# Cross-attention followed by an expert-choice mixture-of-experts feed-forward layer

A Trainium2 kernel in raw Bass, and a series of changes to it. Each change is traced through the code, then its result is given.

The kernel queues steps for five engines through `put`, which records semaphore waits and one completion increment per step, and `emit` later writes each engine's queue out in order. Part one runs 32 attention groups (8 batches times 4 groups of 4 heads): scores and weighted sums on TensorE, exponentials on ScalarE, split remainders and divisions on VectorE, with PSUM banks handed out in rotation by `take_bank`. Side work such as projections, output tiles and routing is placed at fractional times and queued by `fill`, while `deferred` and `soon` hold steps that are queued a little later. Part two picks `K` tokens for each expert from the softmaxed routing logits, and part three gathers those rows, runs the two expert layers and adds the scaled results into `out`. Token lists such as `gen_free`, `hnT_free`, `v_free` and `x_in_free` order each reuse of a buffer after its last readers.

## The inputs

The reference program's inputs, by name, type and shape:

~~~text
x: float32 [8, 512, 512]
ctx_1024: float32 [8, 512, 512]
mask_BxS2_bf1: bool [8, 512]
L0_xattn_Wq: float32 [512, 512]
L0_xattn_bq: float32 [512]
L0_xattn_Wk: float32 [512, 512]
L0_xattn_bk: float32 [512]
L0_xattn_Wv: float32 [512, 512]
L0_xattn_bv: float32 [512]
L0_xattn_Wo: float32 [512, 512]
L0_xattn_bo: float32 [512]
L0_ffn_Ws: float32 [512, 8]
L0_ffn_bs: float32 [8]
L0_ffn_W1: float32 [8, 512, 2048]
L0_ffn_b1: float32 [8, 2048]
L0_ffn_W2: float32 [8, 2048, 512]
L0_ffn_b2: float32 [8, 512]
~~~

## The kernel

This version passes the check below. Parts that the changes do not touch are left out, as marked.

~~~python
from contextlib import ExitStack
import concourse.bass as bass
from concourse import mybir
F32 = mybir.dt.float32
F32R = mybir.dt.float32r
BF16 = mybir.dt.bfloat16
F16 = mybir.dt.float16
I32 = mybir.dt.int32
U8 = mybir.dt.uint8
ALU = mybir.AluOpType
ACT = mybir.ActivationFunctionType
AX = mybir.AxisListType
P = 128
QUAD = 32
BANK = 512
MASKED = 2.0 ** 100
class Sem:
    def __init__(self, ctx, nc, name):
        self.sem = ctx.enter_context(nc.semaphore(name))
        self.count = 0
class Queues:
    def __init__(self):
        self.steps = {"pe": [], "act": [], "dve": [], "pool": [], "sp": []}
    def put(self, engine, waits, run, done=None, by=1):
        if done is not None:
            done.count += by
        self.steps[engine].append((list(waits), run, done, by))
        return None if done is None else (done, done.count)
    def emit(self, engine, handle):
        reached = {}
        for waits, run, done, by in self.steps[engine]:
            for sem, value in waits:
                if reached.get(id(sem), 0) < value:
                    handle.wait_ge(sem.sem, value)
                    reached[id(sem)] = value
            last = run(handle)
            if done is not None:
                last.then_inc(done.sem, by)
def attention_moe_kernel(nc, x, ctx_in, mask, Wq, bq, Wk, bk, Wv, bv, Wo, bo,
                         Ws, bs, W1, b1, W2, b2, out, hn_rows, mask_rows):
    B, S, D = x.shape
    SK = ctx_in.shape[1]
    E = Ws.shape[1]
    F = W1.shape[2]
    DH = QUAD
    H = D // DH
    N = B * S
    K = N // E
    DC = D // P
    TB = S // P
    KT = SK // P
    NT = N // P
    HG = P // DH
    GB = H // HG
    NG = B * GB
    SCALE = float(DH) ** -0.5
    EPS = 1e-5
    ROW = hn_rows.shape[1]
# ... lines 59 to 64 left out
    with ExitStack() as top:
        def sem(name):
            return Sem(top, nc, name)
        def sb(scope, name, shape, dt=F32):
            return scope.enter_context(nc.sbuf_tensor(name, shape, dt))
        NGEN = 6
        ps_att = top.enter_context(nc.psum_tensor("ps_att", [P, BANK], F32))
        ps_den = top.enter_context(nc.psum_tensor("ps_den", [P, BANK], F32))
        ps_gen = [top.enter_context(nc.psum_tensor(f"ps_gen{i}", [P, BANK], F32)) for i in range(NGEN)]
# ... lines 74 to 84 left out
        deferred = []
        def flush():
            while deferred:
                deferred.pop(0)()
        gen_open = set()
        gen_late = set()
        def take_bank():
            i = next(k for k in gen_order if k not in gen_open)
            gen_order.remove(i)
            gen_order.append(i)
            if i in gen_late:
                flush()
            waits, gen_free[i] = gen_free[i], []
            return i, waits
        s_gen = sem("s_gen")
        s_ev_act = sem("s_ev_act")
        s_ev_dve = sem("s_ev_dve")
        def raw(ap):
            return ap.bitcast(F32)
        def three(psum, pairs, e):
            n = len(pairs)
            for i, ((wh, wl), (mh, ml)) in enumerate(pairs):
                e.matmul(psum, lhsT=wh, rhs=mh, start=(i == 0), stop=False)
                e.matmul(psum, lhsT=wh, rhs=ml, start=False, stop=False)
                last = e.matmul(psum, lhsT=wl, rhs=mh, start=False, stop=(i == n - 1))
            return last
# ... lines 111 to 114 left out
        with ExitStack() as p1:
# ... lines 116 to 127 left out
            NST = 3
            kst = [sb(p1, f"kst{i}", [P, HG, SK], F32R) for i in range(NST)]
            qst = [sb(p1, f"qst{i}", [P, HG, S], F32R) for i in range(NST)]
            ROW_MASK, ROWS_MAX, ROWS_ALL = 3 * DH, 3 * DH + 1, 3 * DH + 3
            v_sb = sb(p1, "v_sb", [P, KT, D])
            NP_ = 6
            p_ring = [sb(p1, f"p_ring{i}", [P, S]) for i in range(NP_)]
            NX = 4
# ... lines 136 to 160 left out
            def layernorm(src, dst, t_src, dst_free, then):
# ... lines 162 to 167 left out
                def normalise():
                    tn = put("dve", [t] + dst_free(), lambda e: e.tensor_scalar(
                        dst, src, mv[i][:, 0:1], rstd[i][:, 0:1], ALU.subtract, ALU.mult), s_norm)
                    ln_free[i] = [tn]
                    then(tn)
                deferred.append(normalise)
            def store_split(bank, dst, view, bias, t_full, waits, stored, lo_waits=()):
                if bias is None:
                    t_hi = put("act", [t_full] + waits, lambda e: e.activation(dst[0], view, ACT.Copy), s_ev_act)
                else:
                    t_hi = put("act", [t_full, t_bias] + waits, lambda e: e.activation(
                        dst[0], view, ACT.Identity, bias=bias), s_ev_act)
                def lo():
                    w = [t_full, t_hi, *lo_waits] + waits
                    if bias is None:
                        t_lo = put("dve", w, lambda e: e.tensor_tensor(dst[1], view, raw(dst[0]), ALU.subtract), s_ev_dve)
                    else:
                        t_lo = put("dve", w, lambda e: e.scalar_tensor_tensor(
                            dst[1], view, bias, raw(dst[0]), ALU.add, ALU.subtract), s_ev_dve)
                    gen_free[bank] = [t_hi, t_lo]
                    gen_late.discard(bank)
                    stored(t_hi, t_lo)
# ... lines 190 to 194 left out
            def load_tile(kind, b, t):
                engine, sems = ("sp", s_first_in) if b == 0 else ("pool", s_x_in)
                slot = x_turn[0] % NX
                x_turn[0] += 1
                src = (x_tok if kind == "x" else ctx_tok)[(b * TB + t) * P:(b * TB + t + 1) * P, :]
                tk = put(engine, x_in_free[slot], lambda e: e.dma_start(x_in[slot][:, :], src), sems[slot], 16)
                loaded[kind, b, t] = (slot, tk)
            def normalise_tile(b, t):
                slot, tk = loaded["x", b, t]
                layernorm(x_in[slot][:, :], x_in[slot][:, :], [tk], lambda: [],
                          lambda tn: loaded.update({("x", b, t): (slot, tn)}))
            def transpose_tile(kind, b, t):
                slot, tk = loaded[kind, b, t]
                dst = xT if kind == "x" else cT
                bank, free = take_bank()
                def run(e):
                    for c in range(DC):
                        last = e.transpose(ps_gen[bank][:, c * P:(c + 1) * P], x_in[slot][:, c * P:(c + 1) * P], ident[:, :])
                    return last
# ... lines 214 to 230 left out
            def split_weight(w, c, stage, t_in):
                t_hi = put("act", [t_in], lambda e: e.activation(w_hi[w][:, c, :], stage[:, :], ACT.Copy), s_w_hi)
                t_lo = put("dve", [t_in, t_hi], lambda e: e.tensor_tensor(
                    w_lo[w][:, c, :], stage[:, :], raw(w_hi[w][:, c, :]), ALU.subtract), s_w_lo)
                t_w[w] = [t_hi, t_lo]
                return [t_hi, t_lo]
            def load_weight(w, src):
                def chunk(c):
                    slot = staged[0] % NP_
                    staged[0] += 1
                    t_in = put("sp", stage_free[slot], lambda e: e.dma_start(
                        p_ring[slot][:, :], src[c * P:(c + 1) * P, :]), s_w_in[slot], 16)
                    def split():
                        stage_free[slot] = split_weight(w, c, p_ring[slot], t_in)
                    return split
                return [chunk(c) for c in range(DC)]
            def load_wo(c):
                slot = x_turn[0] % NX
                x_turn[0] += 1
                t_in = put("pool", x_in_free[slot], lambda e: e.dma_start(
                    x_in[slot][:, :], Wo[c * P:(c + 1) * P, :]), s_x_in[slot], 16)
                wo_steps.append(lambda: x_in_free.__setitem__(slot, split_weight("o", c, x_in[slot], t_in)))
# ... lines 253 to 302 left out
            def project_v(b, t):
                bank, free = take_bank()
                cols = slice(t * P, (t + 1) * P)
                tf = put("pe", free + t_tr["c", b] + t_w["v"], lambda e: three(
                    ps_gen[bank][:, :], [((cT[0][:, c, cols], cT[1][:, c, cols]),
                                          (w_hi["v"][:, c, :], w_lo["v"][:, c, :])) for c in range(DC)], e), s_gen)
                t_cT_read[:] = [tf]
                tv = put("act", [tf] + v_free, lambda e: e.activation(v_sb[:, t, :], ps_gen[bank][:, :], ACT.Copy), s_ev_act)
                gen_free[bank] = [tv]
                t_v[b] = tv
# ... lines 313 to 319 left out
            def project_qk(w, g):
# ... lines 321 to 326 left out
                def begin():
                    held["bank"], free = take_bank()
                    gen_open.add(held["bank"])
                    return free
                def finish(tf):
                    bank = held["bank"]
                    gen_open.discard(bank)
                    gen_order.remove(bank)
                    gen_order.append(bank)
                    (t_xT_read if w == "q" else t_cT_read)[:] = [tf]
                    n = ("q", "k").index(w) * DC + c4
                    store_split(bank, [qk[w, "hi"][:, :], qk[w, "lo"][:, :]], ps_gen[bank][:, :],
                                bias_cols[:, n:n + 1], tf, qk_free[w, "hi"], stack, qk_free[w, "lo"])
# ... lines 340 to 360 left out
                def part(i):
# ... lines 362 to 364 left out
                    psum = ps_gen[held["bank"]][:, :]
                    def run(e):
                        e.matmul(psum, lhsT=wh, rhs=mh, start=(i == 0), stop=False)
                        e.matmul(psum, lhsT=wh, rhs=ml, start=False, stop=False)
                        return e.matmul(psum, lhsT=wl, rhs=mh, start=False, stop=(i == DC - 1))
                    tiles = t_tr["x" if w == "q" else "c", b]
                    assert len(tiles) == 2 * TB
                    waits = free + tiles + t_w[w] if i == 0 else []
                    tf = put("pe", waits, run, s_gen)
                    if i == DC - 1:
                        finish(tf)
# ... lines 376 to 381 left out
            def row_max(g, h, t):
                bank, free = take_bank()
                ks, qs = kst[g % NST], qst[g % NST]
                tf = put("pe", free + t_stack["q", g] + t_stack["k", g] + [t_stack["mask", g]], lambda e: e.matmul(
                    ps_gen[bank][:, :], lhsT=qs[0:ROWS_MAX, h, t * P:(t + 1) * P], rhs=ks[0:ROWS_MAX, h, :],
                    start=True, stop=True), s_gen)
                col = h * TB + t
                tm = put("dve", [tf] + maxes_free, lambda e: e.reduce_max(maxes[:, col:col + 1], ps_gen[bank][:, :], AX.X), s_max)
                gen_free[bank] = [tm]
                last_max[0] = (tf, tm)
# ... lines 392 to 399 left out
                def lo():
                    t_lo = put("dve", [tt, t_hi] + nmax_free, lambda e: e.scalar_tensor_tensor(
                        nmax[1][:, :], view, -1.0, raw(nmax[0][:, :]), ALU.mult, ALU.subtract), s_ev_dve)
                    gen_free[bank] = [t_hi, t_lo]
                    gen_late.discard(bank)
                    sm = s_maxrow[g % NST]
                    for r in range(2):
                        row = ROWS_MAX + r
                        dst = qst[g % NST][row:row + 1, :, :].rearrange("p h (t n) -> p (h t) n", n=P)
                        put("pool", [t_hi, t_lo, tf], lambda e, r=r, dst=dst: e.dma_start(raw(dst), raw(nmax[r][:, :])), sm, 16)
                    nmax_free[:] = [(sm, sm.count)]
                    t_maxrow[g] = (sm, sm.count)
# ... lines 412 to 417 left out
            def scores(g, kt, h):
# ... lines 419 to 421 left out
                sc_turn[0] += 1
                ts = put("pe", free + [t_maxrow[g]], lambda e: e.matmul(
                    ps_gen[bank][:, :], lhsT=ks[0:ROWS_ALL, h, kt * P:(kt + 1) * P], rhs=qs[0:ROWS_ALL, h, :],
                    start=True, stop=True), s_st)
                if kt == KT - 1:
                    stack_free[g % NST] = [ts]
                b = g // GB
                te = put("act", [ts, t_keep] + p_free[slot], lambda e: e.activation(
                    p_ring[slot][:, :], ps_gen[bank][:, :], ACT.Exp, scale=keep_scale[:, b:b + 1]), s_exp)
                gen_free[bank] = [te]
                p_slot[g, kt, h] = (slot, te)
            att_free = []
            t_oT = {}
            oT_free = []
            s_nrm, s_oh, s_ol = sem("s_nrm"), sem("s_oh"), sem("s_ol")
            s_rd = sem("s_rd")
            soon = []
            nrm_free = [t_mask, t_bias, t_keep]
            def attend(g, kt, psum):
                b, c4 = divmod(g, GB)
                slots = [p_slot[g, kt, h] for h in range(HG)]
                def run(e):
                    for h in range(HG):
                        w = v_sb[:, kt, (c4 * HG + h) * DH:(c4 * HG + h + 1) * DH] if psum is ps_att else ones[:, :]
                        last = e.matmul(psum[h * DH:(h + 1) * DH, :], lhsT=w, rhs=p_ring[slots[h][0]][:, :],
                                        start=(kt == 0), stop=(kt == KT - 1))
                    return last
                ta = put("pe", [s[1] for s in slots] + [t_v[b], t_const] + (list(att_free) if kt == 0 else []), run, s_av)
                for s in slots:
                    p_free[s[0]] = [ta]
                if psum is ps_att:
                    return
                if kt < KT - 1:
                    return
                if c4 == GB - 1:
                    v_free[:] = [ta]
                tc = put("act", [ta] + nrm_free, lambda e: e.activation(rden[:, :], ps_den[:, :], ACT.Copy), s_nrm)
                ta = put("act", [ta] + nrm_free, lambda e: e.activation(att_n[:, :], ps_att[:, :], ACT.Copy), s_nrm)
                att_free[:] = [ta]
                tr = []
                def quarter(n):
                    c = slice(n * P, (n + 1) * P)
                    t = put("dve", [tc], lambda e: e.reciprocal(rden[:, c], rden[:, c]), s_rd)
                    tr[:] = [t]
                def divide():
                    tr[:] = [put("dve", [ta] + tr, lambda e: e.tensor_tensor(att_n[:, :], att_n[:, :], rden[:, :], ALU.mult), s_rd)]
                def split_output():
                    tn = tr[0]
                    bias = bias_cols[:, 2 * DC + c4:2 * DC + c4 + 1]
                    free = list(oT_free)
                    th = put("act", [tn, t_bias] + free, lambda e: e.activation(
                        oT[0][:, c4, :], att_n[:, :], ACT.Identity, bias=bias), s_oh)
                    def lo():
                        tl = put("dve", [tn, th] + free, lambda e: e.scalar_tensor_tensor(
                            oT[1][:, c4, :], att_n[:, :], bias, raw(oT[0][:, c4, :]), ALU.add, ALU.subtract), s_ol)
                        nrm_free[:] = [th, tl]
                        t_oT[b, c4] = [th, tl]
                    deferred.append(lo)
                soon.extend([lambda n=n: quarter(n) for n in range(S // P)] + [divide, lambda: None, split_output])
            s_x1 = sem("s_x1")
            t_hn = {}
            residual = {}
            def load_residual(b, t):
                rows = slice((b * TB + t) * P, (b * TB + t + 1) * P)
                xs = x_turn[0] % NX
                x_turn[0] += 1
                tr = put("pool", x_in_free[xs], lambda e: e.dma_start(x_in[xs][:, :], x_tok[rows, :]), s_x_in[xs], 16)
                residual[b, t] = (xs, tr)
            def add_bias(b, t):
                xs, tr = residual[b, t]
                tr = put("pool", [tr, t_bias_in], lambda e: e.tensor_tensor(x_in[xs][:, :], x_in[xs][:, :], bo_b[:, :], ALU.add), s_x1)
                residual[b, t] = (xs, tr)
            held_out = {}
            def output_sum(b, t, chunks):
                if chunks[0] == 0:
                    held_out[b, t] = take_bank()
                    gen_open.add(held_out[b, t][0])
                bank, free = held_out[b, t]
                cols = slice(t * P, (t + 1) * P)
                def run(e):
                    for c in chunks:
                        oh, ol = oT[0][:, c, cols], oT[1][:, c, cols]
                        wh, wl = w_hi["o"][:, c, :], w_lo["o"][:, c, :]
                        e.matmul(ps_gen[bank][:, :], lhsT=oh, rhs=wh, start=(c == 0), stop=False)
                        e.matmul(ps_gen[bank][:, :], lhsT=oh, rhs=wl, start=False, stop=False)
                        last = e.matmul(ps_gen[bank][:, :], lhsT=ol, rhs=wh, start=False, stop=(c == GB - 1))
                    return last
                return put("pe", free + t_oT[b, chunks[-1]] + t_w["o"], run, s_gen)
            def output_tile(b, t, chunks=tuple(range(GB))):
                n = b * TB + t
                rows = slice(n * P, (n + 1) * P)
                xs, tr = residual[b, t]
                x1 = x_in[xs]
                tf = output_sum(b, t, chunks)
                bank, _ = held_out[b, t]
                gen_open.discard(bank)
                oT_free[:] = [tf]
                t1 = put("dve", [tf, tr], lambda e: e.tensor_tensor(
                    x1[:, :], ps_gen[bank][:, :], x1[:, :], ALU.add), s_ev_dve)
                gen_free[bank] = [t1]
                ts = put("sp", [t1], lambda e: e.dma_start(out_tok[rows, :], x1[:, :]), s_x1_store, 16)
                def store_row(th):
                    tsh = put("sp", [th], lambda e: e.dma_start(hn_rows[rows, 0:D], x1[:, :]), s_hn_store, 16)
                    t_hn[n] = (xs, th, tsh)
                layernorm(x1[:, :], x1[:, :], [t1], lambda: [ts], store_row)
            s_hnT, s_lg = sem("s_hnT"), sem("s_lg")
            hnT_free, held_lg = [], {}
            held_hnT = {}
            def hnT_of(n):
                return hnT if n < NT - TB else v_sb[:, n - (NT - TB), :].rearrange("p (c t) -> p c t", c=DC)
            def route_tile(b, t):
                n = b * TB + t
                slot, th, tsh = t_hn[n]
                bank, free = take_bank()
                def run(e):
                    for c in range(DC):
                        last = e.transpose(ps_gen[bank][:, c * P:(c + 1) * P], x_in[slot][:, c * P:(c + 1) * P], ident[:, :])
                    return last
                tf = put("pe", free + [th], run, s_gen)
                x_in_free[slot] = [tf, tsh]
                own = hnT_of(n)
                tc = put("act", [tf] + (hnT_free if own is hnT else v_free), lambda e: e.activation(
                    own[:, :, :], ps_gen[bank][:, :].rearrange("p (c t) -> p c t", c=DC), ACT.Copy), s_ev_act)
                gen_free[bank] = [tc]
                held_hnT[n] = tc
            def logits_tile(b, t):
                n = b * TB + t
                bank, free = take_bank()
                own = hnT_of(n)
                def run(e):
                    for c in range(DC):
                        last = e.matmul(ps_gen[bank][c * QUAD:(c + 1) * QUAD, 0:P], lhsT=ws_sb[:, c, :], rhs=own[:, c, :],
                                        start=True, stop=True)
                    return last
                tf = put("pe", free + [held_hnT[n], t_bias_in, t_ws0], run, s_gen)
                lgT = own[:, 0, :]
                held_lg[n] = put("act", [tf], lambda e: e.activation(
                    lgT, ps_gen[bank][:, 0:P], ACT.Copy), s_ev_act)
                gen_free[bank] = [held_lg[n]]
            def logits_back(b, t):
                n = b * TB + t
                bank, free = take_bank()
                tf = put("pe", free + [held_lg[n]], lambda e: e.transpose(ps_gen[bank][:, 0:P], hnT_of(n)[:, 0, :], ident[:, :]), s_gen)
                hnT_free[:] = [tf]
                parts = ps_gen[bank][:, 0:P].rearrange("p (c w) -> p w c", w=QUAD)[:, 0:E, :]
                ts = put("dve", [tf], lambda e: e.reduce_sum(probs[:, n, :], parts, AX.X), s_ev_dve)
                gen_free[bank] = [ts]
                tl = put("dve", [ts], lambda e: e.tensor_tensor(probs[:, n, :], probs[:, n, :], bs_b[:, :], ALU.add), s_lg)
                if t == TB - 1:
                    softmax_rows(b, tl)
            def softmax_rows(b, t):
                v = probs[:, b * TB:(b + 1) * TB, :]
                def wide(a):
                    return a[:, :].rearrange("p (t a) -> p t a", a=1).to_broadcast([P, TB, E])
                t = put("dve", [t], lambda e: e.reduce_max(rt_max[:, :], v, AX.X), s_lg)
                t = put("dve", [t], lambda e: e.tensor_tensor(v, v, wide(rt_max), ALU.subtract), s_lg)
                t = put("act", [t], lambda e: e.activation(v, v, ACT.Exp), s_hnT)
                t = put("dve", [t], lambda e: e.reduce_sum(rt_sum[:, :], v, AX.X), s_lg)
                t = put("dve", [t], lambda e: e.reciprocal(rt_sum[:, :], rt_sum[:, :]), s_lg)
                t = put("dve", [t], lambda e: e.tensor_tensor(v, v, wide(rt_sum), ALU.mult), s_lg)
                rows = hn_rows[b * S:(b + 1) * S, D:D + E].rearrange("(t p) e -> p t e", p=P)
                put("sp", [t], lambda e: e.dma_start(rows, v), s_probs_store, 16)
                return t
            GAPS = 5 * KT
            places = []
            def place(a, b, steps):
                for k, step in enumerate(steps):
                    places.append((a + (b - a) * (k + 0.5) / len(steps), step))
            def each(f, *args):
                return [lambda t=t: f(*args, t) for t in range(TB)]
            for i in range(2, NG):
                k_at, q_at = {2: ((0.0, 0.13), (0.3, 0.45)), 0: ((0.0, 0.14), (0.26, 0.42))}.get(i % GB, ((0.03, 0.22), (0.23, 0.42)))
                place(i - 2 + k_at[0], i - 2 + k_at[1], project_qk("k", i))
                place(i - 2 + q_at[0], i - 2 + q_at[1], project_qk("q", i))
            for i in range(1, NG):
                place(i - 1 + (0.0 if i % GB == 0 else -0.1), i - 1 + 0.68, [lambda h=h, t=t, i=i: row_max(i, h, t) for h in range(HG) for t in range(TB)])
                place(i - 1 + 0.71, i - 1 + 0.74, [lambda i=i: max_rows(i)])
            for b in range(B):
                i = b * GB
                place(i + 0.13, i + 0.28, each(project_v, b))
                if b > 0:
# ... lines 603 to 607 left out
            for b in range(B - 1):
                at = (b + 1) * GB + 0.5
                for step, shift in ((load_residual, -0.24), (add_bias, -0.12), (output_tile, 0.0), (route_tile, 0.15),
                                    (logits_tile, 0.21), (logits_back, 0.27)):
                    place(at + shift, at + shift + 0.52, each(step, b))
            place(0.0, 0.3, [lambda c=c: load_wo(c) for c in range(DC)])
            place(0.4, 0.85, [lambda c=c: wo_steps[c]() for c in range(DC)])
            places.sort(key=lambda p: p[0])
            for step in project_qk("k", 0) + project_qk("q", 0) + project_qk("k", 1) + project_qk("q", 1) :
                step()
                flush()
            wv_steps = load_weight("v", Wv)
            for h in range(HG):
# ... lines 621 to 623 left out
            max_rows(0)
            flush()
            def fill(time):
                flush()
                if soon:
                    soon.pop(0)()
                while places and places[0][0] < time:
                    places.pop(0)[1]()
            for i in range(NG):
                for kt in range(KT):
                    before = (i, kt - 1) if kt else (i - 1, KT - 1)
                    time = [i + (5 * kt + n) / GAPS for n in range(1, 6)]
                    scores(i, kt, 0)
                    scores(i, kt, 1)
                    fill(time[0])
                    if before[0] >= 0:
                        attend(*before, ps_att)
                    fill(time[1])
                    if before[0] >= 0:
                        attend(*before, ps_den)
                    scores(i, kt, 2)
                    fill(time[2])
                    scores(i, kt, 3)
                    fill(time[3])
                    fill(time[4])
                flush()
            flush()
            for t in range(TB):
                load_residual(B - 1, t)
            for t in range(TB):
                add_bias(B - 1, t)
            attend(NG - 1, KT - 1, ps_att)
            attend(NG - 1, KT - 1, ps_den)
            for t in range(TB):
                output_sum(B - 1, t, tuple(range(GB - 1)))
            while soon:
                soon.pop(0)()
            flush()
            for t in range(TB):
                output_tile(B - 1, t, (GB - 1,))
                if t > 0:
                    route_tile(B - 1, t - 1)
                flush()
            route_tile(B - 1, TB - 1)
            for f in (logits_tile, logits_back):
                for t in range(TB):
                    f(B - 1, t)
            t_probs = (s_lg, s_lg.count)
            t_x1_all = [(s_x1_store, s_x1_store.count)]
            t_hn_all = [(s, s.count) for s in (s_hn_store, s_probs_store)]
            t_part1 = [(s, s.count) for s in (s_gen, s_st, s_av, s_ev_act, s_ev_dve, s_exp, s_oh, s_ol, s_nrm, s_rd,
                                              s_norm, s_hnT, s_lg, s_x1)] + t_x1_all + t_hn_all
        gate_stack = top
        idx = sb(gate_stack, "idx", [P, E, K // P], I32)
        HALF = E // 2
        A_N, B_N = QUAD, K // QUAD
        with ExitStack() as p2:
            s_go = sem("s_go")
            pT = sb(p2, "pT", [P, 2 * P])
            expert_of = sb(p2, "expert_of", [P, E])
            same = sb(p2, "same", [P, P], BF16)
            tri = sb(p2, "tri", [P, P], BF16)
            ones_h = sb(p2, "ones_h", [P, P], BF16)
            ones_f = sb(p2, "ones_f", [P, P])
            junk = sb(p2, "junk", [P, 2 * P], BF16)
            cnt = sb(p2, "cnt", [P, 1], F32)
            cnt_h = sb(p2, "cnt_h", [P, 1], BF16)
# ... lines 691 to 694 left out
            thr_b = sb(p2, "thr_b", [P, E])
            marks = sb(p2, "marks", [P, 2, NT, E], BF16)
            tot = [sb(p2, f"tot{i}", [P, 2, NT, E]) for i in range(2)]
            first = sb(p2, "first", [P, 2, NT, E])
            slot_f = sb(p2, "slot_f", [P, NT, E])
            slot_e = sb(p2, "slot_e", [P, NT, E])
            slot_i = sb(p2, "slot_i", [P, NT, E], I32)
            sa = sb(p2, "sa", [P, NT, E], I32)
            sbb = sb(p2, "sbb", [P, NT, E], I32)
            sa_h = sb(p2, "sa_h", [P, NT, E], F16)
            sb_h = sb(p2, "sb_h", [P, NT, E], F16)
            iota = sb(p2, "iota", [P, QUAD], F16)
            tok = sb(p2, "tok", [P, NT], F16)
            hot_a = sb(p2, "hot_a", [P, NT * E, A_N], F16)
            hot_b = sb(p2, "hot_b", [P, NT * E, B_N], F16)
            s_c2, s_sel, s_cnt, s_tot2 = sem("s_c2"), sem("s_sel"), sem("s_cnt"), sem("s_tot2")
            def dve(waits, run):
                return put("dve", waits, run, s_sel)
            TOK0 = N // 2
            put("pool", t_part1, lambda e: e.iota(iota[:, :], pattern=[[1, QUAD]], base=0, channel_multiplier=0,
                                                  allow_small_or_imprecise_dtypes=True), s_c2)
            put("pool", [(s_c2, s_c2.count)], lambda e: e.iota(tok[:, :], pattern=[[P, NT]], base=-TOK0, channel_multiplier=1,
                                             allow_small_or_imprecise_dtypes=True), s_c2)
            put("pool", [(s_c2, s_c2.count)], lambda e: e.memset(ones_h[:, :], 1.0), s_c2)
# ... lines 719 to 722 left out
            t_c2 = (s_c2, s_c2.count)
            t = dve(t_part1, lambda e: e.reduce_max(expert_of[:, :], ident[:, :].rearrange("p (t e) -> p e t", e=E), AX.X))
            t_same = dve([t], lambda e: e.tensor_copy(
                same[:, :].rearrange("p (t e) -> p t e", e=E),
                expert_of[:, :].rearrange("p (a e) -> p a e", a=1).to_broadcast([P, P // E, E])))
            t_thr0 = dve([], lambda e: e.memset(thr[:, :], 0))
            bank, free = take_bank()
            def run(e):
                for r in range(2):
                    last = e.transpose(ps_gen[bank][:, r * P:(r + 1) * P],
                                       probs[:, r * 16:(r + 1) * 16, :].rearrange("p t e -> p (t e)"), ident[:, :])
                return last
# ... lines 735 to 779 left out
            def spread(a, n):
                return a[:, :, :].rearrange("p t e -> p (t e)").rearrange("p (c a) -> p c a", a=1).to_broadcast([P, NT * E, n])
            def count(n):
                return iota[:, 0:n].rearrange("p (a n) -> p a n", a=1).to_broadcast([P, NT * E, n])
# ... lines 784 to 789 left out
            for hf in range(2):
                psum = ps_gen[hf]
                def run(e, hf=hf, psum=psum):
                    for n in range(NT):
                        c = slice(n * E + hf * HALF, n * E + (hf + 1) * HALF)
                        last = e.matmul(psum[:, 0:HALF * B_N], lhsT=hot_a[:, c, :].rearrange("p e a -> p (e a)"),
                                        rhs=hot_b[:, c, :].rearrange("p e b -> p (e b)"), start=(n == 0), stop=(n == NT - 1))
                    return last
# ... lines 798 to 803 left out
        FB = 2 * P
        NPIECE = F // FB
        NF = F // P
        TT = K // P
        with ExitStack() as p3:
            NR, NS = 3, 3
# ... lines 810 to 843 left out
            def load_piece(n):
                ex, j = pieces[n]
                r = n % NR
                w1v = W1[ex, :, j * FB:(j + 1) * FB].rearrange("(c p) f -> p c f", p=P)
                w2v = W2[ex, j * FB:(j + 1) * FB, :].rearrange("(c p) d -> p c d", p=P)
                ta = put("sp", raw_free[r], lambda e: e.dma_start(w1_raw[r][:, :, :], w1v), s_w1_in[r], 16)
                tb = put("sp", raw_free[r], lambda e: e.dma_start(w2_raw[r][:, :, :], w2v), s_w2_in[r], 16)
                t_in[n] = (ta, tb)
            def split_piece(n):
                r, s = n % NR, n % NS
                got = []
                for k, (rw, sp_) in enumerate(((w1_raw[r], w1s[s]), (w2_raw[r], w2s[s]))):
                    th = put("dve", [t_in[n][k]] + split_free[s][k] + t_part2, lambda e, rw=rw, sp_=sp_: e.tensor_copy(
                        sp_[0][:, :, :], rw[:, :, :]), s_split)
                    tl = put("dve", [th], lambda e, rw=rw, sp_=sp_: e.tensor_tensor(
                        sp_[1][:, :, :], rw[:, :, :], raw(sp_[0][:, :, :]), ALU.subtract), s_split)
                    got.append(tl)
                raw_free[r] = [tl]
                t_sp[n] = got
            rows_free = [[] for _ in range(2 * TT)]
            t_rows = {}
            def gather(ex):
                for tt in range(TT):
                    slot = (ex % 2) * TT + tt
                    t_rows[ex, tt] = put("pool", rows_free[slot] + [t_idx] + t_hn_all + t_part2, lambda e, slot=slot, tt=tt: e.indirect_dma_start(
                        rows[slot][:, :], None, hn_rows[:, :], bass.IndirectOffsetOnAxis(ap=idx[:, ex, tt:tt + 1], axis=0)), s_rows[slot], 16)
            hT_free = [[], []]
            t_hT = {}
            def transpose_rows(ex, tt):
                slot = (ex % 2) * TT + tt
                k = tt % 2
                psum = ps_tr[k]
                def run(e):
                    for c in range(DC):
                        last = e.transpose(psum[:, c * P:(c + 1) * P], rows[slot][:, c * P:(c + 1) * P], ident[:, :])
                    return last
                tf = put("pe", tr_free[k] + [t_rows[ex, tt]] + t_part2, run, s_gen)
                view = psum[:, :].rearrange("p (c t) -> p c t", c=DC)
                dst = [d[:, :, tt * P:(tt + 1) * P] for d in hT[ex % 2]]
                th = put("act", [tf] + hT_free[ex % 2], lambda e: e.activation(dst[0], view, ACT.Copy), s_ev_act)
                tl = put("dve", [tf, th] + hT_free[ex % 2], lambda e: e.tensor_tensor(dst[1], view, raw(dst[0]), ALU.subtract), s_ev_dve)
                tr_free[k] = [th, tl]
                t_hT[ex] = [th, tl]
            s_gfree = [[], []]
            t_gel = {}
            def up(ex, j):
                n = ex * NPIECE + j // 2
                w = w1s[n % NS]
                col = slice((j % 2) * P, (j % 2 + 1) * P)
                k = j % 2
                hh = hT[ex % 2]
                tf = put("pe", up_free[k] + [t_sp[n][0]] + t_hT[ex], lambda e: three(
                    ps_up[k][:, :], [((w[0][:, c, col], w[1][:, c, col]), (hh[0][:, c, :], hh[1][:, c, :])) for c in range(DC)], e), s_up)
                if j % 2:
                    split_free[n % NS][0] = [tf]
                if j == NF - 1:
                    hT_free[ex % 2] = [tf]
                bias = b1_cols[:, ex * NF + j:ex * NF + j + 1]
                tg = put("act", [tf, t_b1] + s_gfree[k], lambda e: e.activation(
                    gel[k][:, :], ps_up[k][:, :], ACT.Gelu_apprx_tanh, bias=bias), s_gelu)
                th = put("act", [tf, t_b1] + s_gfree[k], lambda e: e.activation(
                    gel_s[k][0][:, :], ps_up[k][:, :], ACT.Gelu_apprx_tanh, bias=bias), s_gelu)
                up_free[k] = [th]
                tl = put("dve", [th], lambda e: e.tensor_tensor(
                    gel_s[k][1][:, :], gel[k][:, :], raw(gel_s[k][0][:, :]), ALU.subtract), s_gel_lo)
                t_gel[ex, j] = [th, tl]
            def down(ex, j):
                n = ex * NPIECE + j // 2
                w = w2s[n % NS]
                k = j % 2
                def run(e):
                    for tt in range(TT):
                        c = slice(tt * P, (tt + 1) * P)
                        gh, gl = gel_s[k][0][:, c], gel_s[k][1][:, c]
                        wh, wl = w[0][:, j % 2, :], w[1][:, j % 2, :]
                        e.matmul(ps_y[tt], lhsT=gh, rhs=wh, start=(j == 0), stop=False)
                        e.matmul(ps_y[tt], lhsT=gh, rhs=wl, start=False, stop=False)
                        last = e.matmul(ps_y[tt], lhsT=gl, rhs=wh, start=False, stop=(j == NF - 1))
                    return last
                waits = [w for f in y_free for w in f] if j == 0 else []
                tf = put("pe", waits + t_gel[ex, j] + [t_sp[n][1]], run, s_down)
                s_gfree[k] = [tf]
                if j % 2:
                    split_free[n % NS][1] = [tf]
                return tf
            b2_free = [[], []]
            y_sb_free = [[] for _ in range(TT)]
            y_out_free = [[] for _ in range(TT)]
            t_b2 = {}
            def load_b2(ex):
                k = ex % 2
                t_b2[ex] = put("sp", b2_free[k] + t_part2 + t_part1, lambda e: e.dma_start(
                    b2_b[k][:, :], b2[ex:ex + 1, :].to_broadcast([P, D])), s_b2[k], 16)
            t_added = [list(t_x1_all)]
            def finish(ex, tf):
                k = ex % 2
                before = t_added[0]
                mine = []
                for tt in range(TT):
                    slot = k * TT + tt
                    ty = put("dve", [tf, t_b2[ex]] + y_sb_free[tt], lambda e, tt=tt: e.tensor_tensor(
                        y_sb[tt][:, :], ps_y[tt], b2_b[k][:, :], ALU.add), s_yb)
                    y_free[tt] = [ty]
                    to = put("act", [ty] + y_out_free[tt], lambda e, tt=tt, slot=slot: e.activation(
                        y_out[tt][:, :], y_sb[tt][:, :], ACT.Copy, scale=rows[slot][:, D + ex:D + ex + 1]), s_y)
                    y_sb_free[tt] = [to]
                    rows_free[slot] = [to]
                    ta = put("pool", [to] + before, lambda e, tt=tt: e.indirect_dma_start(
                        out_tok, bass.IndirectOffsetOnAxis(ap=idx[:, ex, tt:tt + 1], axis=0),
                        y_out[tt][:, :], None, compute_op=ALU.add), s_add[tt], 16)
                    y_out_free[tt] = [ta]
                    mine.append(ta)
# ... lines 956 to 963 left out
            split_piece(0)
            for tt in range(TT):
                transpose_rows(0, tt)
            split_piece(1)
            gather(1)
            load_b2(1)
            order = [(ex, j) for ex in range(E) for j in range(NF)]
            up(0, 0)
            for i, (ex, j) in enumerate(order):
# ... lines 973 to 991 left out
            def _(e):
                q.emit("sp", e)
            @block.gpsimd
            def _(e):
                q.emit("pool", e)
            @block.scalar
            def _(e):
                q.emit("act", e)
            @block.vector
            def _(e):
                q.emit("dve", e)
            @block.tensor
            def _(e):
                q.emit("pe", e)
_INS = ['x', 'ctx_1024', 'mask_BxS2_bf1', 'L0_xattn_Wq', 'L0_xattn_bq', 'L0_xattn_Wk', 'L0_xattn_bk', 'L0_xattn_Wv',
        'L0_xattn_bv', 'L0_xattn_Wo', 'L0_xattn_bo', 'L0_ffn_Ws', 'L0_ffn_bs', 'L0_ffn_W1', 'L0_ffn_b1', 'L0_ffn_W2',
        'L0_ffn_b2']
def kernel(**inputs):
# ... lines 1010 to 1014 left out
    for name in _INS:
        a = np.ascontiguousarray(inputs[name])
        arrays[f"in_{name}"] = a
        args.append(nc.dram_tensor(f"in_{name}", a.shape, mybir.dt.from_np(a.dtype), kind="ExternalInput").ap())
    b, s, d = inputs['x'].shape
    e = inputs['L0_ffn_Ws'].shape[1]
    out = nc.dram_tensor("out_x", (b, s, d), F32, kind="ExternalOutput").ap()
    hn_rows = nc.dram_tensor("hn_rows", (b * s, d + e), F32, kind="Internal").ap()
    mask_rows = nc.dram_tensor("mask_rows", inputs['mask_BxS2_bf1'].shape, F32R, kind="Internal").ap()
# ... lines 1024 to 1027 left out
~~~

## The check

Each version is built for the chip and then run in the instruction-level simulator with its race detector on. The run must end, and the outputs must be finite and agree with the reference within bounds. A version can fail by a data race (a PSUM bank conflict among them), a semaphore race, a deadlock, NaN or inf, wrong values, a read of memory that it has not written, or a refusal by the build. The simulator fills memory that was never written with NaN and refuses most reads of bytes that still belong to an earlier tile.

## Change 1, to the kernel above

~~~diff
--- before.py
+++ after.py
@@ -911,8 +911,8 @@
                 n = ex * NPIECE + j // 2
                 w = w2s[n % NS]
                 k = j % 2
-                def run(e):
-                    for tt in range(TT):
+                def run(e, tiles=range(TT)):
+                    for tt in tiles:
                         c = slice(tt * P, (tt + 1) * P)
                         gh, gl = gel_s[k][0][:, c], gel_s[k][1][:, c]
                         wh, wl = w[0][:, j % 2, :], w[1][:, j % 2, :]
@@ -920,8 +920,10 @@
                         e.matmul(ps_y[tt], lhsT=gh, rhs=wl, start=False, stop=False)
                         last = e.matmul(ps_y[tt], lhsT=gl, rhs=wh, start=False, stop=(j == NF - 1))
                     return last
-                waits = [w for f in y_free for w in f] if j == 0 else []
-                tf = put("pe", waits + t_gel[ex, j] + [t_sp[n][1]], run, s_down)
+                groups = [[tt] for tt in range(TT)] if j in (0, NF - 1) else [range(TT)]
+                tf = [put("pe", (y_free[g[0]] if j == 0 else []) + t_gel[ex, j] + [t_sp[n][1]],
+                          lambda e, g=g: run(e, g), s_down) for g in groups]
+                done, tf = tf, tf[-1]
                 s_gfree[k] = [tf]
                 if j % 2:
                     split_free[n % NS][1] = [tf]
~~~

The change splits the matmuls of `down` into one queued step per row tile for the first and last `j`, and lets each first step wait only on its own tile's `y_free`. Two things are to be checked: whether each `ps_y[tt]` lies in a bank apart from the tiles still being read, and whether the last step's `s_down` count covers every row tile for the waits built on `tf`.

Each matmul into `ps_y[tt]` writes `D` = 512 fp32 columns, which is 2048 bytes per partition. The Trainium skill, "PSUM — Partial Sum Buffer", gives a bank 2 KiB and a matmul output at most one bank, so each `ps_y[tt]` fills a bank. All four sums stay open from j = 0 to `NF - 1`, so they occupy four banks. In `finish`, the VectorE add that reads `ps_y[tt]` sets `y_free[tt] = [ty]`, and the first step for tile tt has that list among its waits. A matmul into tile 0 may run beside the add that reads tile 1, in another bank, and its `start` clears bits of its own bank only.

For j = 0 and `NF - 1`, `put` raises `s_down.count` four times, and `tf[-1]` carries the highest count. The same page states that matmuls complete in program order, so that count implies all four tiles. `s_gfree[k]`, `split_free` and the returned `tf` all use it. `NF` is even, so the last j also takes the `j % 2` branch. Every reuse waits for all four tiles.

Verdict: it passes the check.

Result: the version passed the check.

## Change 2, to the kernel above

~~~diff
--- before.py
+++ after.py
@@ -475,7 +475,7 @@
                         tl = put("dve", [tn, th] + free, lambda e: e.scalar_tensor_tensor(
                             oT[1][:, c4, :], att_n[:, :], bias, raw(oT[0][:, c4, :]), ALU.add, ALU.subtract), s_ol)
                         nrm_free[:] = [th, tl]
-                        t_oT[b, c4] = [th, tl]
+                        t_oT[b] = [th, tl]
                     deferred.append(lo)
                 soon.extend([lambda n=n: quarter(n) for n in range(S // P)] + [divide, lambda: None, split_output])
             s_x1 = sem("s_x1")
@@ -491,30 +491,19 @@
                 xs, tr = residual[b, t]
                 tr = put("pool", [tr, t_bias_in], lambda e: e.tensor_tensor(x_in[xs][:, :], x_in[xs][:, :], bo_b[:, :], ALU.add), s_x1)
                 residual[b, t] = (xs, tr)
-            held_out = {}
-            def output_sum(b, t, chunks):
-                if chunks[0] == 0:
-                    held_out[b, t] = take_bank()
-                    gen_open.add(held_out[b, t][0])
-                bank, free = held_out[b, t]
-                cols = slice(t * P, (t + 1) * P)
-                def run(e):
-                    for c in chunks:
-                        oh, ol = oT[0][:, c, cols], oT[1][:, c, cols]
-                        wh, wl = w_hi["o"][:, c, :], w_lo["o"][:, c, :]
-                        e.matmul(ps_gen[bank][:, :], lhsT=oh, rhs=wh, start=(c == 0), stop=False)
-                        e.matmul(ps_gen[bank][:, :], lhsT=oh, rhs=wl, start=False, stop=False)
-                        last = e.matmul(ps_gen[bank][:, :], lhsT=ol, rhs=wh, start=False, stop=(c == GB - 1))
-                    return last
-                return put("pe", free + t_oT[b, chunks[-1]] + t_w["o"], run, s_gen)
-            def output_tile(b, t, chunks=tuple(range(GB))):
+            def output_tile(b, t):
+                while soon:
+                    soon.pop(0)()
+                flush()
                 n = b * TB + t
                 rows = slice(n * P, (n + 1) * P)
                 xs, tr = residual[b, t]
                 x1 = x_in[xs]
-                tf = output_sum(b, t, chunks)
-                bank, _ = held_out[b, t]
-                gen_open.discard(bank)
+                bank, free = take_bank()
+                cols = slice(t * P, (t + 1) * P)
+                tf = put("pe", free + t_oT[b] + t_w["o"], lambda e: three(
+                    ps_gen[bank][:, :], [((oT[0][:, c, cols], oT[1][:, c, cols]),
+                                          (w_hi["o"][:, c, :], w_lo["o"][:, c, :])) for c in range(GB)], e), s_gen)
                 oT_free[:] = [tf]
                 t1 = put("dve", [tf, tr], lambda e: e.tensor_tensor(
                     x1[:, :], ps_gen[bank][:, :], x1[:, :], ALU.add), s_ev_dve)
@@ -527,8 +516,6 @@
             s_hnT, s_lg = sem("s_hnT"), sem("s_lg")
             hnT_free, held_lg = [], {}
             held_hnT = {}
-            def hnT_of(n):
-                return hnT if n < NT - TB else v_sb[:, n - (NT - TB), :].rearrange("p (c t) -> p c t", c=DC)
             def route_tile(b, t):
                 n = b * TB + t
                 slot, th, tsh = t_hn[n]
@@ -539,29 +526,27 @@
                     return last
                 tf = put("pe", free + [th], run, s_gen)
                 x_in_free[slot] = [tf, tsh]
-                own = hnT_of(n)
-                tc = put("act", [tf] + (hnT_free if own is hnT else v_free), lambda e: e.activation(
-                    own[:, :, :], ps_gen[bank][:, :].rearrange("p (c t) -> p c t", c=DC), ACT.Copy), s_ev_act)
+                tc = put("act", [tf] + hnT_free, lambda e: e.activation(
+                    hnT[:, :, :], ps_gen[bank][:, :].rearrange("p (c t) -> p c t", c=DC), ACT.Copy), s_ev_act)
                 gen_free[bank] = [tc]
                 held_hnT[n] = tc
             def logits_tile(b, t):
                 n = b * TB + t
                 bank, free = take_bank()
-                own = hnT_of(n)
                 def run(e):
                     for c in range(DC):
-                        last = e.matmul(ps_gen[bank][c * QUAD:(c + 1) * QUAD, 0:P], lhsT=ws_sb[:, c, :], rhs=own[:, c, :],
+                        last = e.matmul(ps_gen[bank][c * QUAD:(c + 1) * QUAD, 0:P], lhsT=ws_sb[:, c, :], rhs=hnT[:, c, :],
                                         start=True, stop=True)
                     return last
                 tf = put("pe", free + [held_hnT[n], t_bias_in, t_ws0], run, s_gen)
-                lgT = own[:, 0, :]
+                lgT = hnT[:, 0, :]
                 held_lg[n] = put("act", [tf], lambda e: e.activation(
                     lgT, ps_gen[bank][:, 0:P], ACT.Copy), s_ev_act)
                 gen_free[bank] = [held_lg[n]]
             def logits_back(b, t):
                 n = b * TB + t
                 bank, free = take_bank()
-                tf = put("pe", free + [held_lg[n]], lambda e: e.transpose(ps_gen[bank][:, 0:P], hnT_of(n)[:, 0, :], ident[:, :]), s_gen)
+                tf = put("pe", free + [held_lg[n]], lambda e: e.transpose(ps_gen[bank][:, 0:P], hnT[:, 0, :], ident[:, :]), s_gen)
                 hnT_free[:] = [tf]
                 parts = ps_gen[bank][:, 0:P].rearrange("p (c w) -> p w c", w=QUAD)[:, 0:E, :]
                 ts = put("dve", [tf], lambda e: e.reduce_sum(probs[:, n, :], parts, AX.X), s_ev_dve)
@@ -647,26 +632,21 @@
                     fill(time[3])
                     fill(time[4])
                 flush()
-            flush()
-            for t in range(TB):
-                load_residual(B - 1, t)
-            for t in range(TB):
-                add_bias(B - 1, t)
             attend(NG - 1, KT - 1, ps_att)
             attend(NG - 1, KT - 1, ps_den)
-            for t in range(TB):
-                output_sum(B - 1, t, tuple(range(GB - 1)))
             while soon:
                 soon.pop(0)()
             flush()
+            for t in range(2):
+                load_residual(B - 1, t)
+                add_bias(B - 1, t)
             for t in range(TB):
-                output_tile(B - 1, t, (GB - 1,))
-                if t > 0:
-                    route_tile(B - 1, t - 1)
+                if t + 2 < TB:
+                    load_residual(B - 1, t + 2)
+                    add_bias(B - 1, t + 2)
+                output_tile(B - 1, t)
                 flush()
-            route_tile(B - 1, TB - 1)
-            for f in (logits_tile, logits_back):
-                for t in range(TB):
+                for f in (route_tile, logits_tile, logits_back):
                     f(B - 1, t)
             t_probs = (s_lg, s_lg.count)
             t_x1_all = [(s_x1_store, s_x1_store.count)]
~~~

The change sums each output tile in one step after draining `soon`, keys `t_oT` by batch alone, keeps all routing in `hnT`, and runs the last batch tile by tile. Two things are to be checked: whether `t_oT[b]` covers every chunk of `oT` when `output_tile` queues its matmuls, and whether each tile's reads of `hnT` precede the next `route_tile` write.

`split_output` queues one `s_oh` step per group and `lo` one `s_ol` step, and c4 = 3 writes `t_oT[b]` last. With four groups per batch its counts are 4(b + 1), so waiting on them needs the steps of c4 = 0 to 2 as well. For b below 7, the `ps_den` call of `attend` for c4 = 3 comes in kt = 0 of group (b + 1)·4, and the first `output_tile` is placed at offset 0.565 of that group. Its `while soon:` and `flush()` leave nothing pending. The tail drains both before its loop too.

For one tile, the `logits_tile` matmuls read `hnT`, the copy into `lgT` waits on their `tf`, and the `logits_back` transpose waits on `held_lg[n]`. `hnT_free` names that transpose, so it covers every access to the tile. Placed offsets are 0.715 for routing, 0.775 for logits and 0.835 for the transpose, each plus 0.13t, so the next routing step, at 0.845 + 0.13t, is queued after `hnT_free` is set. The tail runs the three functions in turn per tile. Each `route_tile` write therefore waits for the previous tile's last read.

Verdict: it passes the check.

Result: the version passed the check.

## Change 3, on top of change 2

~~~diff
--- before.py
+++ after.py
@@ -491,10 +491,23 @@
                 xs, tr = residual[b, t]
                 tr = put("pool", [tr, t_bias_in], lambda e: e.tensor_tensor(x_in[xs][:, :], x_in[xs][:, :], bo_b[:, :], ALU.add), s_x1)
                 residual[b, t] = (xs, tr)
-            def output_tile(b, t):
-                while soon:
-                    soon.pop(0)()
-                flush()
+            held_out = {}
+            def output_sum(b, t, chunks):
+                if chunks[0] == 0:
+                    held_out[b, t] = take_bank()
+                    gen_open.add(held_out[b, t][0])
+                bank, free = held_out[b, t]
+                cols = slice(t * P, (t + 1) * P)
+                def run(e):
+                    for c in chunks:
+                        oh, ol = oT[0][:, c, cols], oT[1][:, c, cols]
+                        wh, wl = w_hi["o"][:, c, :], w_lo["o"][:, c, :]
+                        e.matmul(ps_gen[bank][:, :], lhsT=oh, rhs=wh, start=(c == 0), stop=False)
+                        e.matmul(ps_gen[bank][:, :], lhsT=oh, rhs=wl, start=False, stop=False)
+                        last = e.matmul(ps_gen[bank][:, :], lhsT=ol, rhs=wh, start=False, stop=(c == GB - 1))
+                    return last
+                return put("pe", free + t_oT[b, chunks[-1]] + t_w["o"], run, s_gen)
+            def output_tile(b, t, chunks=tuple(range(GB))):
                 n = b * TB + t
                 rows = slice(n * P, (n + 1) * P)
                 xs, tr = residual[b, t]
~~~

The change removes the draining of `soon` and the `flush()` from the start of `output_tile`, gives it a `chunks` parameter, and defines `output_sum` and `held_out` beside it. Two things are to be checked: whether `t_oT[b]` holds the tokens of the batch's last chunk whenever `output_tile` reads it, and whether `t_hn[n]` has been set by the deferred `normalise` before `route_tile` reads it.

The `ps_den` call of `attend` for c4 = 3 adds seven closures to `soon`: four quarters, `divide`, an empty one and `split_output`. It stands between `fill(time[1])` and `fill(time[2])` of kt = 0, and fills are 1/20 of a group apart. Each fill pops one closure, so `split_output` is queued in the fill at offset 0.45, and the `flush()` that opens the fill at 0.50, if no earlier one, runs its `lo`, which sets `t_oT[b]`. The first `output_tile` is placed at 0.5 + 0.065 = 0.565 and runs in the fill at 0.60. In the tail, `while soon:` and `flush()` stand ahead of the output loop.

`layernorm` appends `normalise` to `deferred`, and its `then(tn)` is `store_row`, which sets `t_hn[n]`. Output tiles sit at 0.565 + 0.13t and routing at 0.715 + 0.13t. That gap of 0.15 spans three fill boundaries, and each fill begins with `flush()`. The tail calls `flush()` between `output_tile` and `route_tile`.

`output_sum` is called nowhere, so its pair key into `t_oT` is never looked up. Both values are set before they are read.

Verdict: it passes the check.

Result: the version passed the check.

## Change 4, to the kernel above

~~~diff
--- before.py
+++ after.py
@@ -561,7 +561,7 @@
             def logits_back(b, t):
                 n = b * TB + t
                 bank, free = take_bank()
-                tf = put("pe", free + [held_lg[n]], lambda e: e.transpose(ps_gen[bank][:, 0:P], hnT_of(n)[:, 0, :], ident[:, :]), s_gen)
+                tf = put("pe", free + [held_lg[n]], lambda e: e.transpose(ps_gen[bank][:, 0:P], hnT[:, 0, :], ident[:, :]), s_gen)
                 hnT_free[:] = [tf]
                 parts = ps_gen[bank][:, 0:P].rearrange("p (c w) -> p w c", w=QUAD)[:, 0:E, :]
                 ts = put("dve", [tf], lambda e: e.reduce_sum(probs[:, n, :], parts, AX.X), s_ev_dve)
~~~

The change makes the transpose in `logits_back` read `hnT[:, 0, :]` for every tile, where before it read column 0 of the buffer that `hnT_of(n)` returns. Two things are to be checked: whether the bytes read are those that the copy behind `held_lg[n]` wrote for every `n`, and whether the token in `hnT_free` orders all reads of `hnT` before its next write.

For n below 28, `hnT_of(n)` is `hnT`, and the transpose reads what `lgT` received. For n = 28 to 31, `own` in `logits_tile` is `v_sb[:, n - (NT - TB), :]` viewed in `DC` chunks, and the copy behind `held_lg[n]` writes the first chunk of that slice. The transpose now reads `hnT[:, 0, :]`, last written by the logits copy of tile 27. `route_tile` sends tiles 28 to 31 to `v_sb`, so nothing refreshes `hnT`. All four transposes deliver tile 27's logits.

`hnT_free` holds the latest transpose, and no later step writes `hnT`. The wait on `held_lg[n]` is a higher `s_ev_act` count than tile 27's copy, so the read is ordered and the bytes are initialised. This place holds.

The fault is therefore in the data. Tokens 3584 to 4095 get, row by row, the probabilities of tokens 3456 to 3583. These go into `probs`, which drives the selection per expert, and into columns `D:D + E` of `hn_rows`, which scale `y_out`. The last batch's 512 tokens are selected and weighted by other tokens' routing, and the output disagrees with the reference.

Verdict: it gives wrong values.

Result: the version gave wrong values.

~~~text
output 0 (8, 512, 512): relative error 1.129e-01 (under 2e-2 is asked for); farthest at (7, 210, 76): 1.0571587085723877 for -1.2628180980682373
~~~

## Change 5, to the kernel above

~~~diff
--- before.py
+++ after.py
@@ -539,9 +539,8 @@
                     return last
                 tf = put("pe", free + [th], run, s_gen)
                 x_in_free[slot] = [tf, tsh]
-                own = hnT_of(n)
-                tc = put("act", [tf] + (hnT_free if own is hnT else v_free), lambda e: e.activation(
-                    own[:, :, :], ps_gen[bank][:, :].rearrange("p (c t) -> p c t", c=DC), ACT.Copy), s_ev_act)
+                tc = put("act", [tf] + hnT_free, lambda e: e.activation(
+                    hnT[:, :, :], ps_gen[bank][:, :].rearrange("p (c t) -> p c t", c=DC), ACT.Copy), s_ev_act)
                 gen_free[bank] = [tc]
                 held_hnT[n] = tc
             def logits_tile(b, t):
~~~

The change makes `route_tile` copy every transposed tile into `hnT` and wait on `hnT_free`, where before the last `TB` tiles went into `v_sb` after `v_free`. Two things are to be checked: whether the buffer that `logits_tile` reads for each `n` is the one that `route_tile` filled, and whether each tile in `hnT` has been read before the next `route_tile` writes it.

`logits_tile` still takes `own = hnT_of(n)`, which for n = 28 to 31 is a slice of `v_sb`. After the edit `route_tile` no longer fills those slices, so the logits of four tiles would come from the attention values left in `v_sb`. Those matmuls are queued after all four routing steps of the last batch.

In the tail, `route_tile(B - 1, t - 1)` runs inside the output loop, and `logits_back` comes only after the fourth routing step. `hnT_free` is set in `logits_back` alone, so for all four copies it names the transpose of tile 27. Tile 29's copy waits on that and on its `tf`. This transpose waits on its bank and on `th`, whose own waits were made in `output_tile(B - 1, 1)`, called before `route_tile(B - 1, 0)`. Tile 28's token `tc` sits only in `held_hnT[28]` and its bank's `gen_free`, and the rotation gives tile 29 another bank.

So two ScalarE copies write all of `hnT` with no wait between them, and the Trainium skill, "ScalarE: Activation LUTs", has back-to-back ACTIVATEs overlap. Tile 29's write races with tile 28's before any logits step is reached.

Verdict: it fails with a data race.

Result: the version failed with a data race.

~~~text
RaceCondition: Single-core race (core 0)
WRITE(hnT) without proper synchronization with prior op WRITE(hnT) which is Activation instruction #880, but this WRITE is only synchronized with Activation instructions through #879.
Prior Instruction I-4331 : ACT Activation wait:S[s_gen]>=1017 out=[dt.float32@hnT_set:[[512, 128], [1, 512]]] in=[dt.float32@ps_gen5_set:[[512, 128], [1, 512]], 0, 1, 0] func=ActivationFunctionType.Copy  update:S[s_ev_act]++1
Current Instruction I-4333 : ACT Activation wait:S[s_gen]>=1019 out=[dt.float32@hnT_set:[[512, 128], [1, 512]]] in=[dt.float32@ps_gen2_set:[[512, 128], [1, 512]], 0, 1, 0] func=ActivationFunctionType.Copy  update:S[s_ev_act]++1
~~~
